# A change to a kernel

A Trainium2 kernel in raw Bass. Each change is traced through the code before it is run; then its result is given, and at the end why.

## The inputs

From the reference program:

~~~python
kernel_name = 'mk_early_fusion_d1_tok_img256_r4_17954a'
~~~

The reference program's inputs, by name, type and shape:

~~~text
x: float32 [16, 3, 224, 224]
txt: float32 [16, 512, 64]
L0_tok_W: float32 [64, 768]
L0_tok_b: float32 [64]
L0_attn_W_qkv: float32 [64, 192]
L0_attn_b_qkv: float32 [192]
L0_attn_W_out: float32 [64, 64]
L0_attn_b_out: float32 [64]
L0_ffn_hl_w: float32 [4, 16, 64]
L0_ffn_hl_b: float32 [4, 16]
L0_ffn_wq: float32 [4, 4, 16, 16]
L0_ffn_wk: float32 [4, 16, 16]
L0_ffn_wv: float32 [4, 16, 16]
L0_ffn_gate_w: float32 [4, 4, 64]
L0_ffn_gate_b: float32 [4, 4]
L0_ffn_ln_g: float32 [16]
L0_ffn_ln_b: float32 [16]
L0_ffn_fc1_w: float32 [16, 16]
L0_ffn_fc1_b: float32 [16]
L0_ffn_fc2_w: float32 [16, 16]
L0_ffn_fc2_b: float32 [16]
L0_ffn_fnorm_g: float32 [16]
L0_ffn_fnorm_b: float32 [16]
L0_ffn_fgate_w: float32 [4, 64]
~~~

## The kernel

This version passes the check below. Parts that the changes do not touch are left out, as marked.

~~~python
import numpy as np
from contextlib import ExitStack
import concourse.bass as bass
from concourse import mybir
from concourse.alu_op_type import AluOpType as ALU
ACT = mybir.ActivationFunctionType
AX = mybir.AxisListType
F32 = mybir.dt.float32
BF16 = mybir.dt.bfloat16
U8 = mybir.dt.uint8
P = 128
BATCH, CHANNELS, IMAGE, PATCH = 16, 3, 224, 16
GRID = IMAGE // PATCH
PATCHES = GRID * GRID
TEXT = 512
E = 64
SEQ = PATCHES + TEXT
TILES = -(-SEQ // P)
TAIL = SEQ - (TILES - 1) * P
PADDED = TILES * P
HEADS, EXPERTS, D = 4, 4, 16
PAIR = 2
PAIRS = BATCH // PAIR
KCHUNKS = CHANNELS * PATCH * PATCH // P
IMG_TAIL = PATCHES - P
TXT_HEAD = P - IMG_TAIL
BANK = 512
LN_EPS = 1e-5
DIV_EPS = 1e-7
NORM_EPS = 1e-12
INNER_EPS = 1e-8
MASKED = -1e30
RAWC = EXPERTS * (D + 1)
SELC = RAWC + EXPERTS * EXPERTS
def columns(parts):
    at, n = {}, 0
    for name, w in parts:
        at[name] = (n, n + w)
        n += w
    return at, n
W1, W1_COLS = columns((("wt", KCHUNKS * E), ("tokb", 1)))
W2, W2_COLS = columns((("wkq", 2 * E), ("wvt", P), ("wout", E), ("bv", P), ("bout", E), ("centre", P), ("bkq", 2),
# ... lines 43 to 45 left out
def packed(columns_of, total, parts):
    w = np.zeros((P, total), np.float32)
    for name, row, block in parts:
        lo, hi = columns_of[name]
        block = np.asarray(block)
        w[row:row + block.shape[0], lo:hi] = block.reshape(block.shape[0], hi - lo)
    return w
def layouts(inputs):
    w = {k: np.asarray(v) for k, v in inputs.items()}
    heads, e_heads = range(HEADS), range(EXPERTS)
    x = w["x"].reshape(PAIRS, PAIR, CHANNELS, GRID, PATCH, GRID, PATCH).transpose(0, 2, 4, 6, 1, 3, 5)
    x = x.reshape(PAIRS, KCHUNKS, P, PAIR, PATCHES).transpose(0, 2, 3, 1, 4)
    txt = np.zeros((BATCH, PADDED, E), np.float32)
    txt[:, PATCHES:SEQ] = w["txt"]
    txt = txt.reshape(BATCH, TILES, P, E).transpose(2, 0, 1, 3)
    wt = w["L0_tok_W"].reshape(E, KCHUNKS, P).transpose(2, 1, 0)
    twice = lambda a, axis: np.concatenate([a, a], axis)
# ... lines 63 to 88 left out
    each = lambda name: rep(np.tile(w[name], HEADS))
    b1 = np.zeros((1, 2 * E), np.float32)
    b1[0, 0:E] = np.tile(w["L0_ffn_fc1_b"], HEADS)
    w3 = packed(W3, W3_COLS, (
        ("sel", 0, sel.reshape(P, HEADS * SELC)), ("f1", 0, f1.reshape(E, 2 * E)), ("f1", E, b1),
        ("f2", 0, f2.reshape(E, E)), ("f2", E, np.tile(w["L0_ffn_fc2_b"], HEADS)[None, :]),
        ("fgw", 0, w["L0_ffn_fgate_w"].T), ("gb", 0, rep(w["L0_ffn_gate_b"])),
        ("lng", 0, each("L0_ffn_ln_g")), ("lnb", 0, each("L0_ffn_ln_b")),
        ("fng", 0, each("L0_ffn_fnorm_g")), ("fnb", 0, each("L0_ffn_fnorm_b")), ("hlt", 0, hl.T)))
    return {"x": x, "txt": txt, "w1": w1, "w2": w2, "w3": w3, "ident": np.eye(P, dtype=np.float32)}
UNITS_S = []
for _j in range(TILES):
# ... lines 101 to 104 left out
UNITS_M = []
for _i in range(TILES):
    _w = TAIL + _i * P
    _cut = _w if _w <= BANK else (_w - P if _w - P <= BANK else BANK)
    for _lo, _hi in ((0, _cut), (_cut, _w)):
        if _lo < _hi:
            _n = min(EXPERTS, BANK // (_hi - _lo))
            UNITS_M += [(_i, _lo, _hi - _lo, _e, _n) for _e in range(0, EXPERTS, _n)]
UNITS = len(UNITS_S)
assert UNITS == len(UNITS_M) == 22
SLOTS = HEADS * UNITS
PV_AT = (10, 18, 25, 27)
PIECES = ((PV_AT[0], 0, 0, BANK),
# ... lines 118 to 126 left out
LAST_UNIT = [max(u for u, x in enumerate(UNITS_S) if x[0] == j) for j in range(TILES)]
Q_PARTS, K_PARTS = (1, 1, 2, 2, 1, 3), (1, 2, 1, 2, 3, 1)
PARTS = len(Q_PARTS)
KDIM = PARTS * D
MROWS = 3
MASK_LAG, OT_AT, SEL_AT = 1, 27, 35
NORM_STEPS = (
    "a_sum", "a_centred", "a_var", "a_norm"
)
FF_STEPS = (
# ... lines 137 to 141 left out
STEPS = {step: (group, steps) for group, steps in (("norm_steps", NORM_STEPS), ("ff_steps", FF_STEPS))
         for step in steps}
def query_tile(i):
    return (0, TAIL) if i == 0 else (TAIL + (i - 1) * P, P)
def rows(tile):
    return P if tile < TILES - 1 else TAIL
def build(nc, a, out):
    ctx = ExitStack()
    with ctx:
        signals = {}
        def S(name):
            if name not in signals:
                signals[name] = ctx.enter_context(nc.semaphore(name))
            return signals[name]
        def sb(name, shape, dt=F32, stack=ctx):
            return stack.enter_context(nc.sbuf_tensor(name, shape, dt))
        H = sb("H", [P, BATCH, TILES, E])
        IDENT = sb("IDENT", [P, P])[:, :]
        IDB = sb("IDB", [P, P], BF16)
        MASKB = sb("MASKB", [P, P], BF16)
        W3S = sb("W3S", [P, W3_COLS])
        part3 = lambda name: W3S[:, W3[name][0]:W3[name][1]]
        HLT = part3("hlt")[0:E + 1, :]
        WQ = sb("WQ", [P, 2, P])
        WK = sb("WK", [P, 2 * E])
        HLD = WK[0:E + 1, E:2 * E]
        WV = sb("WV", [P, HEADS, 32])
        F1, F2, FGW = part3("f1"), part3("f2"), part3("fgw")
        SEL = part3("sel").rearrange("p (n c) -> p n c", n=HEADS)
        R = sb("R", [P, HEADS, TILES, D])
        GB = part3("gb").rearrange("p (n e) -> p n e", n=HEADS)
        LNG, LNB, FNG, FNB = (part3(name).rearrange("p (n d) -> p n d", n=HEADS) for name in ("lng", "lnb", "fng", "fnb"))
        NEG_HALF = sb("NEG_HALF", [P, HEADS * TILES])[:, :]
        PS = ctx.enter_context(nc.psum_tensor("PS", [P, 8, BANK], F32))
        first = ExitStack()
        W1S = sb("W1S", [P, W1_COLS], stack=first)
        WT, TOKB = W1S[:, 0:KCHUNKS * E].rearrange("p (c e) -> p c e", c=KCHUNKS), W1S[:, W1["tokb"][0]:W1["tokb"][1]]
        W2S = sb("W2S", [P, W2_COLS], stack=first)
        part2 = lambda name: W2S[:, W2[name][0]:W2[name][1]]
        X = sb("X", [P, 2, PAIR, KCHUNKS, PATCHES], stack=first)
        TOKT = sb("TOKT", [P, PATCHES], stack=first)
        WKBD = sb("WKBD", [P, P], stack=first)
        WQBD = sb("WQBD", [P, P], stack=first)
        VOBD = sb("VOBD", [P, P], stack=first)
        VOW = sb("VOW", [P, E], stack=first)
        BVW = sb("BVW", [P, E], stack=first)
        BVO = sb("BVO", [P, E], stack=first)
        BKQ = sb("BKQ", [P, 2], stack=first)
        CM = sb("CM", [P, 2], stack=first)
        XC = sb("XC", [P, PAIR * TILES, E], stack=first)
        SQ = sb("SQ", [P, PAIR * TILES, E], stack=first)
        XN = sb("XN", [P, 2, TILES, P], stack=first)
        XNT = sb("XNT", [P, PADDED], stack=first)
# ... lines 195 to 198 left out
        KKS = sb("KKS", [P, 1], stack=first)
        KKD = sb("KKD", [P, P], stack=first)
        GTB = sb("GTB", [P, P], stack=first)
        KV1 = sb("KV1", [P, E], stack=first)
        KVW = sb("KVW", [P, P + 2], stack=first)
        TMP = sb("TMP", [P, TILES, PAIR, E], stack=first)
        ST = sb("ST", [P, 9, TILES * PAIR], stack=first)
        (SUM, VAR, STD, RSTD, K2SE, RK, NQ, QLEN, FQ) = (ST[:, n, :] for n in range(9))
        EPS = sb("EPS", [P, 1], stack=first)
        SN = sb("SN", [P, 4], stack=first)
        first.close()
        PT = [sb(f"PT{j}", [P, EXPERTS, SEQ - j * P]) for j in range(TILES)]
        OT = sb("OT", [P, PADDED])
        RAW = sb("RAW", [P, HEADS, TILES, SELC])
        GL = sb("GL", [P, HEADS * TILES, EXPERTS, EXPERTS + 1])
        MIXP = sb("MIXP", [P, HEADS * TILES, D, EXPERTS])
        Y = sb("Y", [P, HEADS * TILES, D])
        YC = sb("YC", [P, HEADS * TILES, D])
        FX = sb("FX", [P, TILES, HEADS, D])
        FO = sb("FO", [P, TILES, HEADS, D])
        OUT = sb("OUT", [P, TILES, E])
        FXT = sb("FXT", [P, PADDED])
        HXT = sb("HXT", [P, PADDED])
        S4 = sb("S4", [P, 6, HEADS * TILES, EXPERTS])
        QA = [sb(f"QA{p}", [P, HEADS * EXPERTS, SEQ], BF16) for p in range(2)]
        KA = [sb(f"KA{p}", [P, HEADS, SEQ], BF16) for p in range(2)]
        MT = [sb(f"MT{p}", [P, HEADS, SEQ], U8) for p in range(2)]
        VA = [sb(f"VA{p}", [P, TILES, HEADS, 32]) for p in range(2)]
        XFT = [sb(f"XFT{p}", [P, PADDED]) for p in range(2)]
# ... lines 228 to 230 left out
        QR = sb("QR", [P, SEQ])
# ... lines 232 to 234 left out
        MK = sb("MK", [P, SEQ], U8)
        NM = sb("NM", [P, TILES, HEADS * EXPERTS])
        NP = sb("NP", [P, 2, HEADS * EXPERTS])
        NR = sb("NR", [P, TILES, 8])
        NB = sb("NB", [P, 2, TILES, 3, 8], BF16)
        NT = [sb(f"NT{h}", [24, SEQ], BF16) for h in range(2)]
        AC = sb("AC", [P, TILES, E])
        AS = sb("AS", [P, TILES, E])
        AN = sb("AN", [P, TILES, E])
        FOT = FXT[0:E, :]
        RD, LG, EG, W4 = (S4[:, n, :, :] for n in range(4))
        FL, FE = (S4[:, n, 0:TILES, :] for n in (4, 5))
        S1 = sb("S1", [P, 20, HEADS * TILES])
        def it_static(it):
            return it if isinstance(it, int) else None
        def schedule(eng, iteration, its=range(-1, BATCH + 1), slots=None):
            def run(it, p):
                t = it_static(it)
                known = t is not None
                iteration(it, p,
                          C=not known or 0 <= t < BATCH,
                          M=not known or 0 <= t + 1 < BATCH,
                          A=not known or 0 <= t + 2 < BATCH,
                          D1=not known or 0 <= t - 1 < BATCH,
                          prev_a=not known or 0 <= t + 1 < BATCH,
                          first=known and t < 1, **({} if slots is None else {"slots": slots}))
            for it in its:
                run(it, it % 2)
        def early_slots():
            cuts = (0, A_AT[3] - 1, A_AT[5], TURN_AT[0] - 4, TURN_AT[0] + 1, TURN_AT[1] + 1, PROJ_AT[1], PROJ_AT[2] + 3, PROJ_AT[4], SLOTS)
            places = ((3, 1), (4, 1), (5, 1), (6, 0), (6, 1), (7, 0), (7, 1), (8, 0), (8, 1))
            return {place: cuts[n:n + 2] for n, place in enumerate(places)}
        def early(eng, iteration, step, half):
            if (step, half) in early_slots():
                schedule(eng, iteration, (-2,), range(*early_slots()[step, half]))
        def apart(eng):
            eng.sem_inc(S("apart"), 1)
        def done(eng, step, times):
            group, steps = STEPS[step]
            eng.wait_ge(S(group), (times - 1) * len(steps) + steps.index(step) + 1)
        def at_least(eng, name, value):
            if isinstance(value, int) and value <= 0:
                return
            if name in STEPS:
                done(eng, name, value)
            else:
                eng.wait_ge(S(name), value)
        def halves(width):
            return ((0, width // 2), (width // 2, width))
        S_BANKS, M_BANKS, PV_BANK, MISC = (0, 1), (2, 3, 4), 5, 7
        def ring_bank(banks, p, slot):
            return banks[(slot + (p if SLOTS % len(banks) else 0)) % len(banks)]
        def bank_left(banks, it, p, slot):
            ring = len(banks)
            if slot >= ring:
                return it * SLOTS + slot - ring + 1
            last = max(x for x in range(SLOTS) if ring_bank(banks, 1 - p, x) == ring_bank(banks, p, slot))
            return (it - 1) * SLOTS + last + 1
        def first_out(it):
            return isinstance(it, int) and it == 1
        PROJ_HALF = (2, 0, 1)
        OUT_LAG, NORM_LAG = 0, 9
        A_AT = (2, 3, 5, 6, 9, 10)
        RELU_LAG, REST_LAG, CAST_LAG = 0, 2, 8
        PROJ_AT = (22, 31, 38, 45, 65, 74)
        V_AT, TURN_AT, RESID_AT = (3, 7), (16, 19), 20
        DEN_AT, MIX_AT, Y_AT = 17, 31, 35
        FX_AT, FC1_AT, FC2_AT, Z_AT = (49, 50), (52, 55), 60, 63
        FO_AT, FG_AT = (76, 77), 82
        MAX0_AT, MAX1_AT = 67, 9
        SPLIT0_AT, SPLIT1_AT = 55, 6
        CLEARS, WIDE_CLEARS, FIRST_CLEARS = 15, 2, 6
        def known_first_heads(b):
            return isinstance(b, int) and b < HEADS
        TB = TILES * PAIR
        def pair(i):
            return H[:, i * PAIR:(i + 1) * PAIR, :, :].rearrange("p b t e -> p t b e")
        def pair_rows(i):
            return H[:, i * PAIR:(i + 1) * PAIR, :, :].rearrange("p b t e -> p (b t) e")
        def two_banks(bank, width=PADDED):
            return PS[:, bank:bank + 2, :].rearrange("p a n -> p (a n)")[:, 0:width]
        def per_token(x, width=E):
            return x.rearrange("p (t b o) -> p t b o", b=PAIR, o=1).broadcast_to((P, TILES, PAIR, width))
        def per_batch(x):
            return x.rearrange("p (b t o) -> p b t o", b=PAIR, o=1).broadcast_to((P, PAIR, TILES, E))
        def t2_part(lo, hi):
            return PS[:, 4:6, 0:TILES // 2 * (P + 2)].rearrange("p a (t n) -> p a t n", n=P + 2)[:, :, :, lo:hi]
        KK_AT, GT_AT, KVW_AT, Q4S_AT, T2_END = 0, 160, 320, 256, TILES // 2 * (P + 2)
        STEPS_FROM = -2
        block = ctx.enter_context(nc.Block())
        @block.sync
        def _(sp):
            sp.dma_start(W1S[:, :], a["w1"]).then_inc(S("w1_in"), 16)
            def patches(i):
                if i >= 2:
                    sp.wait_ge(S("tok_psum"), i - 1)
                sp.dma_start(X[:, i % 2, :, :, :], a["x"][i, :, :, :, :]).then_inc(S(f"x_in{i}"), 16)
            def txt(i):
                b = slice(i * PAIR, (i + 1) * PAIR)
                sp.dma_start(H[:, b, 2:TILES, :], a["txt"][:, b, 2:TILES, :]).then_inc(S(f"txt_in{i}"), 16)
                sp.dma_start(H[IMG_TAIL:P, b, 1, :], a["txt"][IMG_TAIL:P, b, 1, :]).then_inc(S(f"txt_in{i}"), 16)
            for i in range(2):
# ... lines 337 to 342 left out
            def parts_in(b, p, half, first):
                h8, n2 = half * 8, half * 2
                sp.wait_ge(S("q3"), 6 * b + 2 * half + 4)
                if not first:
                    sp.wait_ge(S("scores"), (b - 2) * SLOTS + (half + 1) * SLOTS // 2)
                for r, (x, y) in enumerate(zip(Q_PARTS, K_PARTS)):
                    sp.dma_start(QA[p][r * D:(r + 1) * D, h8:h8 + 8, :], (Q1, Q2, Q3)[x - 1][:, half, :]
                                 ).then_inc(S(f"q_in{half}"), 16)
                for r, (x, y) in enumerate(zip(Q_PARTS, K_PARTS)):
                    sp.dma_start(KA[p][r * D:(r + 1) * D, n2:n2 + 2, :], (K1, K2B, K3)[y - 1][half * 32:half * 32 + 32, :]
                                 ).then_inc(S(f"k_in{half}"), 16)
            def max_in(b, p, half):
                sp.wait_ge(S("max_sbuf"), 2 * b + half + 1)
                sp.dma_start(QA[p][P - MROWS:P, half * 8:half * 8 + 8, :], NT[half][:, :]).then_inc(S(f"max_in{half}"), 16)
            def iteration(it, p, C, M, A, D1, prev_a, first):
# ... lines 358 to 368 left out
                if A:
                    parts_in(it + 2, p, 0, it_static(it) in (-2, -1))
                if M:
                    max_in(it + 1, 1 - p, 0)
                if D1:
                    sp.wait_ge(S("out_made"), it)
                    b = it - 1
                    o = out[bass.ds(b, 1), :, :] if not isinstance(b, int) else out[b:b + 1, :, :]
                    sp.dma_start(o[:, 0:SEQ - TAIL, :].rearrange("o (t p) e -> p (o t) e", p=P), OUT[:, 0:TILES - 1, :]
                                 ).then_inc(S("out_dma"), 16)
                    sp.dma_start(o[:, SEQ - TAIL:SEQ, :].rearrange("o p e -> (o p) e"), OUT[0:TAIL, TILES - 1, :]
                                 ).then_inc(S("out_dma"), 16)
            schedule(sp, iteration, range(-2, BATCH + 1))
            sp.wait_ge(S("out_dma"), 32 * BATCH)
        @block.gpsimd
        def _(pool):
            def zero_rows(half):
                h8 = HEADS * EXPERTS // 2
                return QA[1][KDIM:P, half * h8:(half + 1) * h8, :].rearrange("p h w -> p (h w)").bitcast(F32)
            clears = [(XFT[0][E:P, :], 0.0), (XFT[0][E:E + 1, :], 1.0), (XFT[1][E:P, :], 0.0), (XFT[1][E:E + 1, :], 1.0), (NM[:, :, :], 0.0),
                      (MT[0][:, :, :], 1), (MT[1][:, :, :], 1), (zero_rows(0), 0.0), (zero_rows(1), 0.0), (KA[1][KDIM:P, :, :], 1.0),
                      (OT[:, :], 1.0), (FXT[E:P, :], 0.0), (FXT[E:E + 1, :], 1.0), (HXT[E:P, :], 0.0), (HXT[E:E + 1, :], 1.0)]
            assert len(clears) == CLEARS
            def clear(first, end):
                for n in range(first, end):
                    pool.memset(*clears[n]).then_inc(S("cleared"), 1)
                    pool.wait_ge(S("cleared"), n + 1)
            def iteration(it, p, C, M, A, D1, prev_a, first, slots=range(SLOTS)):
                def mask(b, n, j):
                    r = rows(j)
                    units = [u for u, x in enumerate(UNITS_S) if x[0] == j and x[1] == j * P]
                    pool.wait_ge(S("exped"), b * SLOTS + n * UNITS + max(units) + 1)
                    apart(pool)
                    pool.affine_select(out=PT[j][0:r, :, 0:r], in_=PT[j][0:r, :, 0:r], pattern=[[0, EXPERTS], [1, r]],
                                       compare_op=ALU.is_ge, fill=0.0, base=0, channel_multiplier=-1
                                       ).then_inc(S("masked"), 1)
                def split_maxima(b, half):
                    h8 = slice(half * 8, half * 8 + 8)
                    count = 2 * b + half + 1
                    pool.wait_ge(S("max_whole"), count)
                    at_least(pool, "max_psum", count - 2)
                    pool.tensor_copy(NB[:, half, :, 0, :], NM[:, :, h8]).then_inc(S("max1"), 1)
                    pool.wait_ge(S("max1"), count)
                    pool.tensor_tensor(NR[:, :, :], NM[:, :, h8], NB[:, half, :, 0, :], ALU.subtract).then_inc(S("max_rest"), 1)
                    pool.wait_ge(S("max_rest"), count)
                    pool.tensor_copy(NB[:, half, :, 1, :], NR[:, :, :]).then_inc(S("max2"), 1)
                    pool.wait_ge(S("max2"), count)
                    pool.tensor_tensor(NB[:, half, :, 2, :], NR[:, :, :], NB[:, half, :, 1, :], ALU.subtract).then_inc(S("max3"), 1)
                for slot in slots:
                    if M and slot == SPLIT0_AT:
                        split_maxima(it + 1, 0)
                    if C and slot == SPLIT1_AT:
                        split_maxima(it, 1)
                    if slot == 10 and it_static(it) == -1:
                        pool.wait_ge(S("w3_in"), 16)
                        for n in range(HEADS):
                            pool.tensor_copy(GL[:, n * TILES:(n + 1) * TILES, :, EXPERTS:EXPERTS + 1].rearrange("p t g o -> p t (g o)"),
                                             GB[:, n:n + 1, :].broadcast_to((P, TILES, EXPERTS))).then_inc(S("gate_bias"), 1)
                    if A:
                        b = it + 2
                        if slot == A_AT[4]:
# ... lines 430 to 434 left out
                            pool.tensor_tensor(S1[:, 3, 0:TILES], S1[:, 2, 0:TILES], NEG_HALF[:, 0:TILES], ALU.pow
                                               ).then_inc(S("a_rstd"), 1)
                        if slot == A_AT[4] + 1 and it_static(it) == -1:
                            pool.wait_ge(S("a_rstd"), 2)
                            clear(CLEARS - 5, CLEARS)
                        for idx, at in enumerate(PROJ_AT):
                            if slot == at + CAST_LAG:
                                half, c = PROJ_HALF[idx // 2], idx % 2
                                lo, hi = halves(SEQ)[c]
                                if half < 2:
                                    src, mid, low = QR[:, lo:hi], Q2[:, half, lo:hi], Q3[:, half, lo:hi]
                                else:
                                    src, mid, low = QR[0:E, lo:hi], K2B[:, lo:hi], K3[:, lo:hi]
                                pool.wait_ge(S("q_rest"), 6 * b + idx + 1)
# ... lines 449 to 454 left out
                    if D1:
# ... lines 456 to 470 left out
                        for name, at, v in (("y", Y_AT + 4, 6), ("z", Z_AT + 4, 12)):
                            if slot == at:
# ... lines 473 to 477 left out
                                pool.tensor_tensor(S1[:, v + 1, :], S1[:, v, :], NEG_HALF, ALU.pow).then_inc(S(f"{name}_rstd"), 1)
                        if slot == SLOTS - 1:
                            done(pool, "fgate", b + 1)
                            if not first_out(it):
# ... lines 482 to 489 left out
                    for n in range(-1, HEADS):
                        for j in range(TILES):
                            if slot == n * UNITS + LAST_UNIT[j] + MASK_LAG:
                                if n >= 0 and C:
                                    mask(it, n, j)
                                if n < 0 and D1:
                                    mask(it - 1, HEADS - 1, j)
            zeros = [(WKBD[:, :], 0.0), (WQBD[:, :], 0.0), (VOBD[:, :], 0.0), (GTB[:, :], 0.0), (KVW[:, :], 0.0),
                     (WV[:, :, :], 0.0), (WQ[E:P, :, :], 0.0), (WK[E:P, :], 0.0), (NEG_HALF, -0.5), (K2N[:, :, P:P + 1], 1.0),
                     (KVW[0:E, P:P + 1], 1.0), (KVW[E:P, P + 1:P + 2], 1.0), (EPS[:, :], LN_EPS)]
            for n, (dst, value) in enumerate(zeros):
                pool.memset(dst, value).then_inc(S("zeroed"), 1)
                pool.wait_ge(S("zeroed"), n + 1)
            clear(0, FIRST_CLEARS)
            for step in range(STEPS_FROM, PAIRS + 1):
                nx, back = step + 1, step - 1
                if 0 <= nx < PAIRS:
                    pool.wait_ge(S("rstd"), nx + 1)
                    at_least(pool, "gt_psum", nx - 1)
                    pool.tensor_tensor(XN[:, nx % 2, :, :].rearrange("p t (b e) -> p b t e", b=PAIR),
                                       XC[:, :, :].rearrange("p (b t) e -> p b t e", b=PAIR), per_batch(RSTD),
                                       ALU.mult).then_inc(S("xn"), 1)
                    pool.wait_ge(S("w_bvo"), 1)
                    pool.tensor_tensor(pair(nx), pair(nx),
                                       BVO[:, :].rearrange("p (t b e) -> p t b e", t=1, b=1).broadcast_to((P, TILES, PAIR, E)),
                                       ALU.add).then_inc(S("h_bias"), 1)
                    if 1 <= nx <= CLEARS - 5 - FIRST_CLEARS:
                        pool.wait_ge(S("h_bias"), nx + 1)
                        clear(FIRST_CLEARS + nx - 1, FIRST_CLEARS + nx)
                early(pool, iteration, step, 0)
                if 0 <= back:
                    pool.wait_ge(S("t2"), 2 * (back + 1))
                    pool.wait_ge(S("h_vo"), back + 1)
                    pool.tensor_tensor(pair(back), pair(back), TMP[:, :, :, :], ALU.add).then_inc(S("h2_done"), 1)
                early(pool, iteration, step, 1)
            pool.wait_ge(S("h2_done"), PAIRS)
            schedule(pool, iteration)
        @block.scalar
        def _(act):
            def iteration(it, p, C, M, A, D1, prev_a, first, slots=range(SLOTS)):
                def exponentials(slot):
                    n, u = divmod(slot, UNITS)
                    j, lo, w, e0, ne = UNITS_S[u]
                    count = it * SLOTS + slot
                    r = rows(j)
                    act.wait_ge(S("scores"), count + 1)
                    if UNITS_S[u - 1][0] != j or u == 0:
                        at_least(act, "summed", (it * HEADS + n - 1) * TILES + j + 1)
                    act.activation(PT[j][0:r, e0:e0 + ne, lo - j * P:lo - j * P + w],
                                   PS[0:r, ring_bank(S_BANKS, p, slot), 0:ne * w].rearrange("p (e w) -> p e w", e=ne),
                                   ACT.Exp).then_inc(S("exped"), 1)
                def raw(b, n):
                    act.wait_ge(S("raw_psum"), b * HEADS + n + 1)
                    if n == 0:
                        at_least(act, "mixed", HEADS * b)
                    act.copy(RAW[:, n, :, :], PS[:, 7, 0:TILES * SELC].rearrange("p (t c) -> p t c", t=TILES)).then_inc(S("raw"), 1)
                def maxima(b, half):
                    act.wait_ge(S("max_psum"), 2 * b + half + 1)
                    at_least(act, f"max_in{half}", 16 * b)
                    act.copy(NT[half][:, :], PS[0:24, 7, 0:SEQ // 2].bitcast(BF16)).then_inc(S("max_sbuf"), 1)
                for slot in slots:
                    if C:
                        exponentials(slot)
                    if slot == MAX1_AT + OUT_LAG and C:
                        maxima(it, 1)
                    if slot == MAX0_AT + OUT_LAG and M:
                        maxima(it + 1, 0)
                    if D1 and slot == SEL_AT + 1 + OUT_LAG + 3 * UNITS - SLOTS:
                        raw(it - 1, HEADS - 1)
                    for n in range(HEADS - 1):
                        if C and slot == SEL_AT + 1 + OUT_LAG + n * UNITS:
                            raw(it, n)
                    if A:
                        b = it + 2
                        if slot == A_AT[2]:
                            done(act, "a_centred", b + 1)
                            act.activation(AS[:, :, :], AC[:, :, :], ACT.Square).then_inc(S("a_squared"), 1)
                        for c, at in enumerate(TURN_AT):
                            if slot == at + OUT_LAG:
                                lo, hi = halves(PADDED)[c]
                                act.wait_ge(S("xft_psum"), 2 * b + c + 1)
                                act.copy(XFT[p][0:E, lo:hi], PS[0:E, 7, 0:hi - lo]).then_inc(S("xft"), 1)
                        if slot == RESID_AT + OUT_LAG and known_first_heads(b):
                            act.wait_ge(S("resid_psum"), b + 1)
                            act.copy(R[:, b, :, :], PS[:, MISC, 0:TILES * D].rearrange("p (t d) -> p t d", t=TILES)).then_inc(S("resid"), 1)
                        for idx, at in enumerate(PROJ_AT):
                            if slot == at + OUT_LAG:
                                half, c = PROJ_HALF[idx // 2], idx % 2
                                lo, hi = halves(SEQ)[c]
                                act.wait_ge(S("proj"), 6 * b + idx + 1)
                                at_least(act, "q3", 6 * b + idx - 1)
                                if half == 0:
                                    act.wait_ge(S("pads"), 2 * b + c + 1)
                                act.copy(QR[:, lo:hi], PS[:, MISC, 0:hi - lo]).then_inc(S("q_out"), 1)
                            if slot == at + OUT_LAG + 1:
                                half, c = PROJ_HALF[idx // 2], idx % 2
                                lo, hi = halves(SEQ)[c]
                                if c == 0 and half < 2:
                                    at_least(act, f"q_in{half}", 16 * PARTS * b)
                                if c == 0 and half == 2:
                                    at_least(act, "k_in0", 16 * PARTS * b)
                                    at_least(act, "k_in1", 16 * PARTS * b)
                                dst, src = (Q1[:, half, lo:hi], QR[:, lo:hi]) if half < 2 else (K1[:, lo:hi], QR[0:E, lo:hi])
                                act.wait_ge(S("q_out"), 6 * b + idx + 1)
                                act.copy(dst, src).then_inc(S("q1"), 1)
# ... lines 595 to 635 left out
            for step in range(STEPS_FROM, PAIRS + 1):
                tk, nx, mid, back = step + 2, step + 1, step, step - 1
                MID, BACK = 0 <= mid < PAIRS, 0 <= back
# ... lines 639 to 699 left out
        def _(dve):
            def stage(ins, name):
                ins.then_inc(S(STEPS[name][0] if name in STEPS else name), 1)
            def iteration(it, p, C, M, A, D1, prev_a, first, slots=range(SLOTS)):
                def maximum(b, slot):
                    n, u = divmod(slot, UNITS)
                    i, lo, w, e0, ne = UNITS_M[u]
                    r = query_tile(i)[1]
                    heads = slice(n * EXPERTS + e0, n * EXPERTS + e0 + ne)
                    dst = NM[0:r, i, heads] if lo == 0 else NP[0:r, i - (TILES - 2), heads]
                    dve.wait_ge(S("max_scores"), b * SLOTS + slot + 1)
                    if slot % (SLOTS // 2) == 0:
                        at_least(dve, "max_rest", 2 * (b - 1) + slot // (SLOTS // 2) + 1)
                    dve.tensor_reduce(dst, PS[0:r, ring_bank(M_BANKS, 1 - p, slot), 0:ne * w].rearrange("p (e w) -> p e w", e=ne), AX.X, ALU.max,
                                      negate=True).then_inc(S("maxed"), 1)
                def whole_maxima(b, half):
                    h8 = slice(half * 8, half * 8 + 8)
                    dve.wait_ge(S("maxed"), b * SLOTS + (half + 1) * SLOTS // 2)
                    stage(dve.tensor_tensor(NM[:, TILES - 2:TILES, h8], NM[:, TILES - 2:TILES, h8], NP[:, :, h8], ALU.min), "max_whole")
                def sums(b, n, q):
                    dve.wait_ge(S("summed"), (b * HEADS + n + 1) * TILES)
                    dve.wait_ge(S("pads_in"), 16 * EXPERTS * (b + 1))
                    at_least(dve, "raw_psum", b * HEADS + n)
                    stage(dve.tensor_tensor(OT[:, 0:SEQ], PS[:, PV_BANK:PV_BANK + 2, :].rearrange("p a w -> p (a w)")[:, 0:SEQ],
                                            MT[q][:, n, :], ALU.mult), "ot")
                def inner_norm(name, b, slot, at, src, v, gain, bias, dst):
# ... lines 726 to 742 left out
                    if slot == at + NORM_LAG + 2:
                        done(dve, f"{name}_gain", b + 1)
                        stage(dve.tensor_tensor(dst, YC[:, :, :] if name == "z" else YC[:, :, :].rearrange("p (n t) d -> p n t d", n=HEADS),
                                                bias[:, 0:1, :].broadcast_to((P, k24, D)) if name == "z" else
                                                bias[:, 0:1, :].rearrange("p o (t d) -> p o t d", t=1).broadcast_to((P, HEADS, TILES, D)),
                                                ALU.add), f"{name}_out")
                for slot in slots:
                    if M:
                        if slot == 0:
                            dve.wait_ge(S("cleared"), 5)
                        maximum(it + 1, slot)
                        if slot == SLOTS // 2:
                            whole_maxima(it + 1, 0)
                    if C and slot == 0:
                        whole_maxima(it, 1)
                    if D1 and slot == OT_AT + 3 * UNITS - SLOTS:
                        sums(it - 1, HEADS - 1, 1 - p)
                    for n in range(HEADS - 1):
                        if C and slot == OT_AT + n * UNITS:
                            sums(it, n, p)
                    if A:
# ... lines 764 to 766 left out
                        if slot == A_AT[0]:
                            if it_static(it) == -2:
                                dve.wait_ge(S("h2_done"), 1)
                            stage(dve.reduce_sum(S1[:, 0, 0:TILES], h, AX.X), "a_sum")
# ... lines 771 to 779 left out
                        for idx, at in enumerate(PROJ_AT):
                            if slot == at + REST_LAG:
                                half, c = PROJ_HALF[idx // 2], idx % 2
                                lo, hi = halves(SEQ)[c]
                                r = P if half < 2 else E
                                top = Q1[:, half, lo:hi] if half < 2 else K1[:, lo:hi]
                                dve.wait_ge(S("q1"), 6 * b + idx + 1)
                                stage(dve.tensor_tensor(QR[0:r, lo:hi], QR[0:r, lo:hi], top, ALU.subtract), "q_rest")
# ... lines 788 to 792 left out
                    if D1:
# ... lines 794 to 850 left out
                        if slot == FG_AT + 1:
                            done(dve, "fg_max", b + 1)
                            stage(dve.tensor_tensor(FL, FL, bf(14), ALU.subtract), "fg_sub")
                        if slot == SLOTS - 1:
                            dve.wait_ge(S("fg_exp"), b + 1)
                            stage(dve.reduce_sum(S1[:, 14, 0:TILES], FE, AX.X), "fg_sum")
                        if slot == SLOTS - 1:
                            done(dve, "fg_sum", b + 1)
                            stage(dve.reciprocal(S1[:, 15, 0:TILES], S1[:, 14, 0:TILES]), "fg_rec")
                        if slot == SLOTS - 1:
                            done(dve, "fg_rec", b + 1)
                            stage(dve.tensor_tensor(FE, FE, bf(15), ALU.mult), "fgate")
            for dst, value in ((QA[0][KDIM:P, :, :], 0.0), (KA[0][KDIM:P, :, :], 1.0)):
                dve.memset(dst, value).then_inc(S("wide_cleared"), 1)
            def attention_weights():
# ... lines 866 to 905 left out
            for step in range(STEPS_FROM, PAIRS + 1):
                nx, mid, back = step + 1, step, step - 1
                NORM, MID, BACK = 0 <= nx < PAIRS, 0 <= mid < PAIRS, 0 <= back
# ... lines 909 to 954 left out
                    stage(dve.reciprocal(RK, K2SE), "rk")
                    dve.wait_ge(S("rk"), mid + 1)
                    at_least(dve, "gt_psum", mid)
                    stage(dve.tensor_tensor(K2N[:, :, 0:P].rearrange("p t (b e) -> p t b e", b=PAIR), k2t, per_token(RK), ALU.mult), "kn")
                if BACK:
                    dve.wait_ge(S("t2_psum"), back + 1)
                    q2s = PS[:, 4, T2_END:T2_END + TB]
                    stage(dve.tensor_scalar(q2s.rearrange("p (a t b) -> p a t b", a=2, b=PAIR), t2_part(P, P + 2), DIV_EPS, NORM_EPS,
                                            ALU.add, ALU.mult), "q2s_eps")
                    dve.wait_ge(S("q2s_eps"), back + 1)
                    dve.wait_ge(S("q_len"), back + 1)
                    stage(dve.tensor_tensor(QLEN, q2s, NQ, ALU.max), "nq")
                    dve.wait_ge(S("nq"), back + 1)
                    stage(dve.reciprocal(FQ, QLEN), "fq")
                    dve.wait_ge(S("fq"), back + 1)
                    at_least(dve, "h2_done", back)
                    for a in range(2):
                        t3 = slice(a * TILES // 2, (a + 1) * TILES // 2)
                        stage(dve.tensor_tensor(TMP[:, t3, :, :],
                                                PS[:, 4 + a, 0:TILES // 2 * (P + 2)].rearrange("p (t n) -> p t n", n=P + 2)[:, :, 0:P]
                                                .rearrange("p t (b e) -> p t b e", b=PAIR),
                                                FQ.rearrange("p (t b o) -> p t b o", b=PAIR, o=1)[:, t3, :, :]
                                                .broadcast_to((P, TILES // 2, PAIR, E)), ALU.mult), "t2")
                early(dve, iteration, step, 1)
            dve.wait_ge(S("h2_done"), PAIRS)
            schedule(dve, iteration)
        @block.tensor
        def _(pe):
            last_taken = [None, 0]
            def iteration(it, p, C, M, A, D1, prev_a, first, slots=range(SLOTS)):
                if it == -2 and slots.start == 0:
                    last_taken[:] = ["img_in_h", 2 * PAIRS]
                def side_bank(name, count):
                    at_least(pe, last_taken[0], last_taken[1])
                    last_taken[:] = [name, count]
                def side(width):
                    return PS[:, MISC, 0:width]
                def scores(slot):
                    n, u = divmod(slot, UNITS)
                    j, lo, w, e0, ne = UNITS_S[u]
                    r = rows(j)
                    if slot % (SLOTS // 2) == 0:
                        pe.wait_ge(S(f"max_in{n // 2}"), 16 * (it + 1))
                    at_least(pe, "exped", bank_left(S_BANKS, it, p, slot))
                    h0 = n * EXPERTS + e0
                    pe.matmul(PS[0:r, ring_bank(S_BANKS, p, slot), 0:ne * w], KA[p][:, n, j * P:j * P + r],
                              QA[p][:, h0:h0 + ne, lo:lo + w], start=True, stop=True).then_inc(S("scores"), 1)
                def max_scores(b, q, slot):
                    n, u = divmod(slot, UNITS)
                    i, lo, w, e0, ne = UNITS_M[u]
                    s0, r = query_tile(i)
                    if slot % (SLOTS // 2) == 0:
                        pe.wait_ge(S(f"q_in{n // 2}"), 16 * PARTS * (b + 1))
                        pe.wait_ge(S(f"k_in{n // 2}"), 16 * PARTS * (b + 1))
                    at_least(pe, "maxed", bank_left(M_BANKS, b, q, slot))
                    diagonal = lo + w == TAIL + i * P
                    bank = PS[0:r, ring_bank(M_BANKS, q, slot), 0:ne * w]
                    for e in range(ne):
                        mm = pe.matmul(bank[:, e * w:(e + 1) * w], QA[q][0:P - MROWS, n * EXPERTS + e0 + e, s0:s0 + r],
                                       KA[q][0:P - MROWS, n, lo:lo + w], start=(e == 0), stop=(not diagonal and e == ne - 1))
                    if diagonal:
                        mm = pe.matmul(bank.rearrange("p (e w) -> p e w", e=ne)[:, :, w - r:w], IDB[:, 0:r],
                                       MASKB[:, 0:r].rearrange("p (e w) -> p e w", e=1).broadcast_to((P, ne, r)),
                                       start=False, stop=True)
                    mm.then_inc(S("max_scores"), 1)
                def weighted_sums(b, n, q, piece):
                    _, j, lo, hi = PIECES[piece]
                    r = rows(j)
                    first_of_tile = piece == 0 or PIECES[piece - 1][1] != j
                    last_of_tile = piece == len(PIECES) - 1 or PIECES[piece + 1][1] != j
                    if first_of_tile:
                        pe.wait_ge(S("masked"), (b * HEADS + n) * TILES + j + 1)
                    if piece == 0:
                        at_least(pe, "ot", b * HEADS + n)
                        if n == 0:
                            pe.wait_ge(S("va"), 2 * b + 2)
                    bank, at = divmod(lo, BANK)
                    of_bank = [x for x, (_, _, lo_x, _) in enumerate(PIECES) if lo_x // BANK == bank]
                    for e in range(EXPERTS):
                        mm = pe.matmul(PS[32 * e:32 * e + 32, PV_BANK + bank, at:at + hi - lo], VA[q][0:r, j, n, :],
                                       PT[j][0:r, e, lo - j * P:hi - j * P], start=(piece == of_bank[0]),
                                       stop=(piece == of_bank[-1]))
                    if last_of_tile:
                        mm.then_inc(S("summed"), 1)
                def to_tokens(b, n, part):
                    if part == 0:
                        side_bank("raw", b * HEADS + n + 1)
                        pe.wait_ge(S("ot"), b * HEADS + n + 1)
                    for t in range(part * TILES // 2, (part + 1) * TILES // 2):
                        mm = pe.matmul(side(TILES * SELC)[:, t * SELC:(t + 1) * SELC], OT[:, t * P:(t + 1) * P], SEL[:, n, :],
                                       start=True, stop=True)
                    if part == 1:
                        mm.then_inc(S("raw_psum"), 1)
                def turn_maxima(b, half):
                    side_bank("max_sbuf", 2 * b + half + 1)
                    pe.wait_ge(S("max3"), 2 * b + half + 1)
                    bank = PS[0:24, MISC, 0:SEQ // 2].bitcast(BF16)
                    apart(pe)
                    for i in range(TILES):
                        s0, r = query_tile(i)
                        mm = pe.transpose(bank[:, s0:s0 + r], NB[0:r, half, i, :, :], IDB[0:r, 0:r])
                    mm.then_inc(S("max_psum"), 1)
                def turn(src, t0, t1):
                    for t in range(t0, t1):
                        mm = pe.transpose(side(BANK)[0:E, (t - t0) * P:(t - t0 + 1) * P], src(t), IDENT)
                    return mm
                for slot in slots:
                    if C:
                        if slot == 0:
                            pe.wait_ge(S("cleared"), CLEARS)
                        scores(slot)
                    if M:
                        if slot == 0:
                            pe.wait_ge(S("wide_cleared"), WIDE_CLEARS)
                        max_scores(it + 1, 1 - p, slot)
                    for n in range(-1, HEADS):
                        for piece, (at, *_) in enumerate(PIECES):
                            if slot == n * UNITS + at:
                                if n >= 0 and C:
                                    weighted_sums(it, n, p, piece)
                                if n < 0 and D1:
                                    weighted_sums(it - 1, HEADS - 1, 1 - p, piece)
                    if C and slot == MAX1_AT:
                        turn_maxima(it, 1)
                    if M and slot == MAX0_AT:
                        turn_maxima(it + 1, 0)
                    for part in range(2):
                        if D1 and slot == SEL_AT + part + 3 * UNITS - SLOTS:
                            to_tokens(it - 1, HEADS - 1, part)
                        for n in range(HEADS - 1):
                            if C and slot == SEL_AT + part + n * UNITS:
                                to_tokens(it, n, part)
                    if A:
                        b = it + 2
                        for c, at in enumerate(TURN_AT):
                            if slot == at:
# ... lines 1091 to 1093 left out
                                turn(lambda t: AN[:, t, :], *((0, TILES // 2), (TILES // 2, TILES))[c]).then_inc(S("xft_psum"), 1)
                        if slot == RESID_AT and known_first_heads(b):
                            side_bank("resid", b + 1)
                            pe.wait_ge(S("xft"), 2 * b + 2)
# ... lines 1098 to 1101 left out
                        for idx, at in enumerate(PROJ_AT):
                            if slot == at:
# ... lines 1104 to 1106 left out
                                if idx == 0:
                                    pe.wait_ge(S("xft"), 2 * b + 2)
                                    pe.wait_ge(S("cleared"), 4)
                                w = WQ[:, half, :] if half < 2 else WK[:, :]
                                pe.matmul(side(hi - lo), w, XFT[p][:, lo:hi], start=True, stop=True).then_inc(S("proj"), 1)
                    if M:
# ... lines 1113 to 1155 left out
            def tokens(i):
                pe.wait_ge(S("w1_in"), 16)
                pe.wait_ge(S(f"x_in{i}"), 16)
                at_least(pe, "img_in_h", 2 * i)
                for c in range(KCHUNKS):
                    for b in range(PAIR):
                        mm = pe.matmul(PS[b * E:(b + 1) * E, 7, 0:PATCHES], WT[:, c, :], X[:, i % 2, b, c, :],
                                       start=(c == 0), stop=(c == KCHUNKS - 1))
                mm.then_inc(S("tok_psum"), 1)
            def turn_image(i):
                pe.wait_ge(S("ident_in"), 16)
                pe.wait_ge(S("tokt"), i + 1)
                pe.transpose(PS[:, 7, 2 * P:3 * P], TOKT[:, 0:P], IDENT)
                pe.transpose(PS[0:IMG_TAIL, 7, 3 * P:4 * P], TOKT[:, P:PATCHES], IDENT).then_inc(S("img_psum"), 1)
            def attention_weights():
                pe.wait_ge(S("w2_in"), 16)
                pe.matmul(PS[:, 6, 0:E], part2("wvt")[0:E, :], part2("wout")[0:E, :], start=True, stop=True)
                pe.matmul(PS[:, 6, E:2 * E], part2("bv")[0:E, :], part2("wout")[0:E, :], start=True, stop=True)
                pe.matmul(PS[:, 6, 2 * E:2 * E + 2], part2("centre"), part2("bkq"), start=True, stop=True).then_inc(S("w_made"), 1)
            def main_weights():
                hl = part2("hl")[0:E, :]
                pe.matmul(PS[0:E + 1, 0, 0:256], hl, part2("bq")[0:E, :], start=True, stop=True)
                pe.matmul(PS[0:E + 1, 0, 256:384], hl, part2("bkv")[0:E, :], start=True, stop=True).then_inc(S("w_main_psum"), 1)
            def attention_step(step):
                tk, mid, back = step + 2, step, step - 1
                MID, BACK = 0 <= mid < PAIRS, 0 <= back
# ... lines 1182 to 1259 left out
def kernel(**inputs):
# ... lines 1261 to 1266 left out
    for name, v in layouts(inputs).items():
        v = np.ascontiguousarray(v)
        arrays["in_" + name] = v
        aps[name] = nc.dram_tensor("in_" + name, v.shape, _mybir.dt.from_np(v.dtype), kind="ExternalInput").ap()
    out = nc.dram_tensor("out_0", (BATCH, SEQ, E), _mybir.dt.float32, kind="ExternalOutput").ap()
    build(nc, aps, out)
    result = _run(nc, [arrays], core_ids=[0])
    return result.results[0]["out_0"]
~~~

## The check

Each version is built for the chip and then run in the instruction-level simulator with its race detector on. The run must end, and the outputs must be finite and agree with the reference within bounds. A version can fail by a data race, a semaphore race, a deadlock, NaN or inf, wrong values, a read of memory that it has not written, or a refusal by the build. The simulator fills memory that was never written with NaN and refuses most reads of bytes that still belong to an earlier tile.

## Change 1, to the kernel above

~~~diff
--- before.py
+++ after.py
@@ -290,6 +290,14 @@
                 return it * SLOTS + slot - ring + 1
             last = max(x for x in range(SLOTS) if ring_bank(banks, 1 - p, x) == ring_bank(banks, p, slot))
             return (it - 1) * SLOTS + last + 1
+        def score_bank(it, p, slot):
+            if it_static(it) == BATCH - 1:
+                return (S_BANKS + M_BANKS)[slot % 5]
+            return ring_bank(S_BANKS, p, slot)
+        def score_bank_left(it, p, slot):
+            if it_static(it) == BATCH - 1:
+                return it * SLOTS + slot - 4 if slot >= 5 else it * SLOTS + slot - 1
+            return bank_left(S_BANKS, it, p, slot)
         def first_out(it):
             return isinstance(it, int) and it == 1
         PROJ_HALF = (2, 0, 1)
@@ -536,7 +544,7 @@
                     if UNITS_S[u - 1][0] != j or u == 0:
                         at_least(act, "summed", (it * HEADS + n - 1) * TILES + j + 1)
                     act.activation(PT[j][0:r, e0:e0 + ne, lo - j * P:lo - j * P + w],
-                                   PS[0:r, ring_bank(S_BANKS, p, slot), 0:ne * w].rearrange("p (e w) -> p e w", e=ne),
+                                   PS[0:r, score_bank(it, p, slot), 0:ne * w].rearrange("p (e w) -> p e w", e=ne),
                                    ACT.Exp).then_inc(S("exped"), 1)
                 def raw(b, n):
                     act.wait_ge(S("raw_psum"), b * HEADS + n + 1)
@@ -995,9 +1003,11 @@
                     r = rows(j)
                     if slot % (SLOTS // 2) == 0:
                         pe.wait_ge(S(f"max_in{n // 2}"), 16 * (it + 1))
-                    at_least(pe, "exped", bank_left(S_BANKS, it, p, slot))
+                    at_least(pe, "exped", score_bank_left(it, p, slot))
+                    if it_static(it) == BATCH - 1 and slot == len(S_BANKS):
+                        pe.wait_ge(S("maxed"), BATCH * SLOTS)
                     h0 = n * EXPERTS + e0
-                    pe.matmul(PS[0:r, ring_bank(S_BANKS, p, slot), 0:ne * w], KA[p][:, n, j * P:j * P + r],
+                    pe.matmul(PS[0:r, score_bank(it, p, slot), 0:ne * w], KA[p][:, n, j * P:j * P + r],
                               QA[p][:, h0:h0 + ne, lo:lo + w], start=True, stop=True).then_inc(S("scores"), 1)
                 def max_scores(b, q, slot):
                     n, u = divmod(slot, UNITS)
@@ -1024,6 +1034,8 @@
                     last_of_tile = piece == len(PIECES) - 1 or PIECES[piece + 1][1] != j
                     if first_of_tile:
                         pe.wait_ge(S("masked"), (b * HEADS + n) * TILES + j + 1)
+                        if it_static(b) == BATCH - 1:
+                            pe.wait_ge(S("exped"), b * SLOTS + n * UNITS + LAST_UNIT[j] + 1)
                     if piece == 0:
                         at_least(pe, "ot", b * HEADS + n)
                         if n == 0:
~~~

### Trace

1. Hunks in order.
 - Hunk 1 adds `score_bank` and `score_bank_left`. For `it == BATCH - 1` (15) the score ring becomes PSUM banks 0..4.
 - Hunk 2 makes the ScalarE exponential read `PS[0:r, score_bank(it, p, slot), ...]`.
 - Hunk 3 makes the TensorE score matmul write that bank, waits `exped` by the new count, and adds a `maxed` wait at slot 2 of iteration 15.
 - Hunk 4 adds an `exped` wait in `weighted_sums` when `b` is 15, at the first piece of a tile.

2. Names and constants. `SLOTS` = 4·22 = 88, `BATCH` = 16, and `schedule` passes plain ints, by default from -1 to 16. `it_static(15)` is 15, `S_BANKS + M_BANKS` is (0,1,2,3,4), and both tuples are defined above the new functions. `LAST_UNIT` is a module name. `scores` and `exponentials` are called only under `C`, so `it` is never 16 there. Writer and reader call the same function with the same `it, p, slot`, so the banks agree. Shapes are unchanged: one bank per matmul and one PSUM input to the activation.

3. Does the entry into iteration 15 free banks 0 and 1 correctly? In iteration 14, `SLOTS % 2` is 0, so slot 86 used bank 0 and slot 87 used bank 1. `exped` reaches 14·88+87 = 1319 after slot 86 and 1320 after slot 87. The new count at slot 0 is `15*88 + 0 - 1` = 1319, and at slot 1 it is 1320. Both match the last reader exactly.

4. Ring inside iteration 15.
 - Slot 2 writes bank 2 after `exped` >= 1321, slot 3 writes bank 3 after 1322, and slot 4 writes bank 4 after 1323. The earlier score ring never used these banks, so the counts are stricter than needed but reachable: they ask for exponentials of slots 0, 1 and 2.
 - Slot 5 writes bank 0 after 1320+5-4 = 1321, which is slot 0's exponential.
 - Slot 44 (bank 4) waits 1360. Its predecessor, slot 39, gives 1320+40 = 1360.
 - Slot 87 (bank 2) waits 1403. Slot 82 gives 1320+83 = 1403.

 Every reuse has its reader complete, so neither an overwrite nor a bank collision arises between these two engines.

5. Are banks 2, 3 and 4 still being read by VectorE? `max_scores` runs under `M`, that is for iterations -1 to 14. The last is `b` = 15 in iteration 14. `maximum` increments `maxed` once per slot, so the total is 16·88 = 1408 = `BATCH * SLOTS`. The wait sits at `slot == len(S_BANKS)` = 2, before the first matmul into bank 2. Slots 3 and 4 follow it on the TensorE queue. The earlier TensorE writes into those banks precede the reductions that were counted. At `it` = 15 `M` is false, so no later maximum uses them. The `maxed` wait closes this.

6. Can that wait hang? It needs VectorE to finish `maximum(15, 87)`, in iteration 14 slot 87. In ordinary iterations `max_scores` at slot 2 waits for the previous occupant of its bank. The three-bank ring is continuous because of `+ p`, so the occupant three units back is slot 87 of the previous batch. The count is therefore `(b-1)*88+88`, the same dependence at the same slot. In `for slot in slots`, `maximum` precedes the other slot-87 VectorE work. All max-score matmuls for batch 15 were issued in iteration 14, before TensorE reached this point. The only difference is that the wait stands before `scores(2)` instead of just after it. `scores(2)` would have to be needed by `maximum(15, 87)` for a cycle. VectorE reaches it without any printed wait on iteration 15 exponentials. No cycle appears in the printed lines.

7. Does the longer run-ahead let `weighted_sums` read unwritten columns of `PT[j]`? The pool's `mask` waits only for units with `x[1] == j * P`, the diagonal chunk. From the mirrored `UNITS_M` widths, tiles 0 and 1 (708 and 580 columns) would also have trailing units. The `UNITS_S` lines are left out, so that layout is an inference. With the two-bank ring, `scores(slot)` waited for the exponential of slot-2. With five banks it waits only for slot-5, so the ordering would weaken. Hunk 4 asks for `exped` >= `b*88 + n*22 + LAST_UNIT[j] + 1`. The exponential at slot `n*22 + LAST_UNIT[j]` raises `exped` to exactly that. It covers every unit of tile `j`, whatever the layout. Later pieces of the same tile follow on the same queue.

8. Can the hunk 4 wait hang? For tiles whose last unit is diagonal, `masked` already implies the count. For tiles 0 and 1 the inferred last units are 5 and 11. The first piece stands at `PV_AT[0]` = 10. The piece table is partly left out, but in the unchanged ring a piece reading the trailing columns depended on exponentials of slots at least two behind it, so the scores it needs are already issued. Among ScalarE's own preceding waits in those slots are `raw`, whose second part TensorE issues at slot 36+22n, and `maxima` at slot 9. In each slot `exponentials` comes first, and TensorE has passed the matching slot. No cycle is shown.

9. Head 3 spills into iteration 16. There `weighted_sums(it - 1, HEADS - 1, ...)` has `b` = 15, so the wait applies. For tile 5 it asks 1320+66+21+1 = 1408, the final `exped` total if unit 21 belongs to tile 5. ScalarE has issued all 88 exponentials in iteration 15, so the total is reachable.

10. Does ScalarE overwrite `PT[j]` too early? It still waits `summed` >= `(it*4+n-1)*6+j+1` at a tile's first unit, which counts the last reader for the previous head. `masked` precedes those sums, so the pool's in-place select is ordered before the rewrite. Ring depth plays no part.

11. Buffers that might have relied on the short ring: `QA[1]` and `KA[1]` get no new projections in iteration 15, since `A` needs `it + 2 < 16`. The maxima rows for half 1 are still guarded by `max_in1` at slot 44, and those for half 0 by `max_in0`. `side_bank` guards bank 7 explicitly. Banks 5 and 6 keep their `ot` wait.

12. Other users of banks 2..4 late in the run: `two_banks`, `t2_part` and the bank 4 reads belong to setup, which ends before `schedule`. The feed-forward section of `iteration` is partly left out. Its printed neighbours all go through `side`, bank 7. No printed late access touches banks 2..4.

13. Semaphores: `exped` is incremented only by the exponentials shown and `maxed` only by `maximum`. Both counts are cumulative and no clear is visible. A threshold is met by one ordered stream, so no ambiguous wait appears.

14. Weighing. The riskiest new access is the slot-2 score matmul into bank 2, closed by `pe.wait_ge(S("maxed"), BATCH * SLOTS)`. Next is the `PT` read under looser run-ahead, closed by the new `exped` wait. Nothing found fails. The remaining doubt is the left-out feed-forward lines. The forecast is that the version passes.

Verdict before the run: it passes the check (chance of passing: 90 in 100).

### Result

The version passed the check. It also gave the right result on a Trainium2 chip.

## Why change 1 passed

A near version failed with a data race:

~~~text
RaceCondition: Single-core race (core 0)
READ(PT3) without proper synchronization with prior op WRITE(PT3) which is Activation instruction #2055, but this READ is only synchronized with Activation instructions through #2054.
Prior Instruction I-8131 : ACT Activation wait:S[scores]>=1404 out=[dt.float32@PT3_set+128:[[1296, 128], [324, 2], [1, 196]]] in=[dt.float32@PS_set+1536:[[4096, 128], [1, 392]], 0, 1, 0] func=ActivationFunctionType.Exp  update:S[exped]++1
[cut]
~~~

From that version to this one:

~~~diff
--- before.py
+++ after.py
@@ -1035,4 +1035,6 @@
                     if first_of_tile:
                         pe.wait_ge(S("masked"), (b * HEADS + n) * TILES + j + 1)
+                        if it_static(b) == BATCH - 1:
+                            pe.wait_ge(S("exped"), b * SLOTS + n * UNITS + LAST_UNIT[j] + 1)
                     if piece == 0:
                         at_least(pe, "ot", b * HEADS + n)
~~~

The weakest place is `weighted_sums` reading `PT[j]`. The pool's `mask` waits only for units with `x[1] == j * P`, so `masked` says nothing about a later unit of the tile. With two score banks, `scores(slot)` had waited for the exponential of slot-2, and later sums on the TensorE queue inherited that. In iteration 15 the five-bank ring waits only for slot-5.

The near version lacked the `exped` wait. Its message names an Exp that waits `scores` >= 1404. That is slot 83 of iteration 15 (head 3, unit 17), which writes 2 experts by 196 columns of `PT3` at element offset 128, past the diagonal block. The source offset 1536 is bank 3, and 83 % 5 = 3. The unordered read is likely a `weighted_sums` matmul of batch 15, since the message does not name it.

`pe.wait_ge(S("exped"), b * SLOTS + n * UNITS + LAST_UNIT[j] + 1)` covers every unit of tile j, at least 1404 here. The deciding rule comes from the code and the message: a count proves only the increments it includes. The other new risk, banks 2 to 4, is closed by `pe.wait_ge(S("maxed"), BATCH * SLOTS)`, which is 1408.

The trace in hindsight. The forecast was right. Step 7 decided it, with step 5 for the new banks.

Step 6 is false where it says "The three-bank ring is continuous because of `+ p`" and gives slot 2 the count "`(b-1)*88+88`". After a batch with q = 1, the next has q = 0: slot 2 takes bank 4, last used by slot 85, so the count is (b-1)·88+86. Slot 1 is the one that waits for slot 87. The no-cycle finding stands.

Step 7's guess "tiles 0 and 1 (708 and 580 columns) would also have trailing units" is too narrow: the message shows tile 3 with one at unit 17.

Steps 7, 8 and 12 rested on left-out lines or a guess. The run settles the hang doubts of steps 6 and 8, and no late access to banks 2 to 4 failed.

To carry over. When a score ring is deepened, list the readers downstream of the exponentials that were ordered only by the old ring's short reuse wait. Check that each has a count covering every unit it reads, not only the masked diagonal one.
